# A change to a kernel

A Trainium2 kernel in Tile. Each change is traced through the code before it is run; then its result is given, and at the end why.

## The inputs

The reference program's inputs, by name, type and shape:

~~~text
x: float32 [4, 512, 128, 64]
L0_conv_ln_attn_g: float32 [8192]
L0_conv_ln_attn_b: float32 [8192]
L0_conv_ln_freq_g: float32 [8192]
L0_conv_ln_freq_b: float32 [8192]
L0_conv_ln_time_g: float32 [8192]
L0_conv_ln_time_b: float32 [8192]
L0_conv_Wk: float32 [8192, 64]
L0_conv_Wv: float32 [8192, 64]
L0_conv_Wr: float32 [8192, 64]
L0_conv_Wo: float32 [64, 8192]
L0_conv_w_decay: float32 [64]
L0_conv_freq_W: float32 [64, 64, 3]
L0_conv_freq_b: float32 [64]
L0_conv_time_W: float32 [8192, 1, 3]
L0_conv_time_b: float32 [8192]
L0_conv_time_ln_g: float32 [8192]
L0_conv_time_ln_b: float32 [8192]
L0_conv_ffn_W1: float32 [64, 256]
L0_conv_ffn_b1: float32 [256]
L0_conv_ffn_W2: float32 [256, 64]
L0_conv_ffn_b2: float32 [64]
L1_conv_w_real: float32 [64, 128, 128]
L1_conv_w_imag: float32 [64, 128, 128]
~~~

## The kernel

This version passes the check below. Parts that the changes do not touch are left out, as marked.

~~~python
from contextlib import ExitStack, nullcontext
import numpy as np
import concourse.bass as bass
import concourse.tile as tile
from concourse import mybir
from concourse.masks import make_identity
from concourse._compat import with_exitstack
F32 = mybir.dt.float32
AF = mybir.ActivationFunctionType
ALU = mybir.AluOpType
PSUM = bass.MemoryType.PSUM
DRAM = bass.MemoryType.DRAM
P = 128
T = 512
NF = 128
H = 64
D = NF * H
NCH = D // P
SL = 512
NS = D // SL
NPR = NCH // 2
NT = T // P
S = 64
FF = 4 * H
M = 128
KMA = 25
HALO = KMA // 2
TURN = 16
MODES = np.concatenate([np.arange(0, M, 4), np.arange(2, M, 4), np.arange(1, M, 2)])
IMAG = np.roll(MODES, H)
HALVES = np.arange(D).reshape(-1, 2, 2, 2, H)
HALVES[:, 1] = HALVES[:, 1, :, ::-1].copy()
HALVES = HALVES.reshape(D)
EPS = 1e-5
G1, B1, G2, B2, G3, B3, TB, G4, B4, W0, W1, W2 = range(12)
@with_exitstack
def conv_seq_kernel(
    ctx: ExitStack,
    tc: tile.TileContext,
    x: bass.AP,
# ... lines 41 to 50 left out
    fb2: bass.AP,
    wri: bass.AP,
    dftv: bass.AP,
    dftd: bass.AP,
    dfte: bass.AP,
    idfte: bass.AP,
    idfto: bass.AP,
    avg: bass.AP,
    avgh: bass.AP,
    out: bass.AP,
):
    B = x.shape[0]
    dram = ctx.enter_context(tc.tile_pool(name="dram", bufs=1, space=DRAM))
    x4 = [dram.tile([T, D], F32, tag=f"x4_{b}", name=f"x4_{b}") for b in range(B)]
    after = layer0(tc, dram, x, xt, vecs, wkvr, wo, wdec, wconv, fbias, w1, fb1, w2, fb2, x4)
    layer1(tc, x4, wri, dftv, dftd, dfte, idfte, idfto, avg, avgh, out, after)
@with_exitstack
def layer0(ctx, tc, dram, x, xt, vecs, wkvr, wo, wdec, wconv, fbias, w1, fb1, w2, fb2, x4):
    nc = tc.nc
    B = x.shape[0]
    x2d = [dram.tile([NCH, P, T], F32, tag=f"x2_{b}", name=f"x2_{b}") for b in range(B)]
    tod = [dram.tile([NCH, P, T], F32, tag=f"to_{b}", name=f"to_{b}") for b in range(B)]
    cgd = dram.tile([NCH, 2, P], F32, tag="cgd", name="cgd")
    decay = ctx.enter_context(tc.tile_pool(name="decay", bufs=1))
    fr = ctx.enter_context(tc.tile_pool(name="fr", bufs=3))
    wxp = ctx.enter_context(tc.tile_pool(name="wxp", bufs=2))
    const = ctx.enter_context(tc.tile_pool(name="const", bufs=1))
    bk = ctx.enter_context(tc.tile_pool(name="bk", bufs=2))
    rowp = ctx.enter_context(tc.tile_pool(name="rowp", bufs=1))
    tiny = ctx.enter_context(tc.tile_pool(name="tiny", bufs=2))
    ps_a = ctx.enter_context(tc.tile_pool(name="ps_a", bufs=1, space=PSUM))
    ps_c = ctx.enter_context(tc.tile_pool(name="ps_c", bufs=1, space=PSUM))
    ps_s = ctx.enter_context(tc.tile_pool(name="ps_s", bufs=1, space=PSUM))
    ps_m = ctx.enter_context(tc.tile_pool(name="ps_m", bufs=1, space=PSUM))
    ps_p = ctx.enter_context(tc.tile_pool(name="ps_p", bufs=1, space=PSUM))
    def two(pool, tag):
        return pool.tile([P, 2, SL], F32, tag=tag, name=tag)
    ident = const.tile([P, P], F32, name="ident")
    make_identity(nc, ident)
    mhalf = const.tile([P, NT], F32, name="mhalf")
    nc.gpsimd.memset(mhalf, -0.5)
    ones = const.tile([P, 32], F32, name="ones")
    nc.gpsimd.memset(ones, 1.0)
    pick = const.tile([P, 2], F32, name="pick")
    nc.gpsimd.memset(pick, 0.0)
    for q in range(4):
        nc.gpsimd.memset(pick[32 * q : 32 * q + 1, q % 2 : q % 2 + 1], 1.0 / D)
    onesd = const.tile([P, 1], F32, name="onesd")
    nc.gpsimd.memset(onesd, 1.0 / D)
    def load(name, src):
        t = const.tile(list(src.shape), F32, name=name)
        nc.scalar.dma_start(t, src)
        return t
    vec = load("vec", vecs)
# ... lines 105 to 111 left out
    sel = fr.tile([P, 2, 2, S], F32, name="sel", bufs=1)
# ... lines 113 to 117 left out
    decb = decay.tile([P, T], F32, name="decb")
    nc.vector.tensor_copy(decb, dec.to_broadcast([P, T]))
    cgs = [fr.tile([P, P], F32, name=f"cg{k}", bufs=1) for k in range(3)]
    for cg in cgs:
        nc.gpsimd.memset(cg, 0.0)
    at_one = const.tile([P, 2], F32, name="at_one")
    nc.vector.tensor_reduce(at_one[:, 0:1], ident.rearrange("p (q k) -> p q k", k=32)[:, :, 1], mybir.AxisListType.X, ALU.add)
    nc.vector.tensor_scalar(at_one[:, 1:2], at_one[:, 0:1], -1.0, 1.0, ALU.mult, ALU.add)
    cbias = const.tile([P, NCH], F32, name="cbias")
    tb_all = vec[:, TB, :]
    fix = vec[:, G3 : B3 + 1, :].rearrange("p k c -> p c k")
    AHEAD = 14
    halves = [slice(0, H), slice(H, P)]
    def neighbours(q, c):
        return (c - 1, q), (c + 1, 1 - q)
    def rows_of(q, d):
        return 1 - q if d < 0 else q
    def prepare():
        both = rowp.tile([P, SL], F32, tag="rg", name="both")[:, 0:P].rearrange("p (k c) -> p k c", k=2)
        pcs = two(ps_c, "c"), two(ps_m, "m")
        for k, v in ((0, G2), (1, B2)):
            for r in range(2):
                for q in range(2):
                    j = r if q == 0 else 1 - r
                    o, src = pcs[r][:, k, 0:NCH], vec[:, v, :]
                    at = slice(2 * q + j, NCH, 4)
                    nc.tensor.matmul(
                        o[:, at], lhsT=wc_sb[:, q, 0:P], rhs=src[:, at], start=q == 0, stop=True,
                        skip_group_check=True,
                    )
                for q in range(2):
                    j = r if q == 0 else 1 - r
                    for d, n in neighbours(q, 0):
                        first, last = 2 * q + j, 2 * q + j + NCH - 4
                        first, last = first + 4 * (first + d < 0), last - 4 * (last + d >= NCH)
                        qn = (first + d) // 2 % 2
                        rs = halves[rows_of(qn, d)]
                        nc.tensor.matmul(
                            pcs[r][halves[n], k, first : last + 1 : 4], lhsT=wc_sb[rs, qn, P:],
                            rhs=vec[rs, v, first + d : last + d + 1 : 4], start=False, stop=True,
                            skip_group_check=True,
                        )
        for r in range(2):
            for q in range(2):
                at = slice(2 * q + (r if q == 0 else 1 - r), NCH, 4)
                nc.vector.tensor_scalar_mul(both[:, 0, at], pcs[r][:, 0, at], -1.0)
                nc.vector.tensor_scalar(both[:, 1, at], pcs[r][:, 1, at], fb_sb, None, ALU.add)
# ... lines 165 to 167 left out
        cgt = rowp.tile([P, SL], F32, tag="state", name="cgt")[:, 0:P]
# ... lines 169 to 171 left out
        t012 = rowp.tile([P, SL], F32, tag="rg", name="t012")[:, 0 : 3 * NCH].rearrange("p (k c) -> p k c", k=3)
# ... lines 173 to 183 left out
    sums = {}
    def rsqrt(rs, var):
        nc.gpsimd.tensor_scalar(rs, var, EPS, None, ALU.add)
        nc.gpsimd.tensor_tensor(rs, rs, mhalf, ALU.pow)
    def cols(name):
        return tiny.tile([P, NT], F32, tag=name, name=name)
    def spread(ps, col):
        for t in range(NT):
            nc.tensor.matmul(
                ps[:, t * P : (t + 1) * P], lhsT=col[:, t : t + 1].to_broadcast([P, P]), rhs=ident,
                start=True, stop=True,
            )
    def add_up(st, i, pair, squares, first, last):
        for j in range(2):
            for k, src in ((0, pair), (1, squares)):
                q = 2 * j + k
                nc.tensor.matmul(
                    st[32 * q : 32 * q + 32, :], lhsT=ones, rhs=src[:, j, :],
                    start=first, stop=last,
                )
    def finish(st, bank, tag):
        s_sb = rowp.tile([P, SL], F32, tag="s", name="s_sb")
        nc.scalar.copy(s_sb, st)
        yield CHAIN
        pm = bank()
# ... lines 209 to 213 left out
        me = tiny.tile([P, NT, 2], F32, tag=f"me{tag}", name="me")
        nc.vector.tensor_copy(me.rearrange("p t k -> p (t k)"), pm[:, 0 : 2 * NT])
        return me[:, :, 0], me[:, :, 1]
    def moments(mean, square, tag):
        var, rs, mrs = cols(f"var{tag}"), cols(f"rs{tag}"), cols(f"mrs{tag}")
        nc.vector.tensor_tensor(var, mean, mean, ALU.mult)
        nc.vector.tensor_tensor(var, square, var, ALU.subtract)
        rsqrt(rs, var)
        nc.vector.tensor_tensor(mrs, mean, rs, ALU.mult)
        return rs, mrs
    def rows(bank, a, b, names):
        both = rowp.tile([P, 2, SL], F32, tag=names, name=names)
        for k, col in enumerate((a, b)):
            pb = bank()
            spread(pb, col)
            nc.scalar.copy(both[:, k, :], pb)
            yield CHAIN
        return both[:, 0, :], both[:, 1, :]
    def pair_of(row):
        return row.unsqueeze(1).to_broadcast([P, 2, SL])
    def load_x(b, i):
        xp = fr.tile([P, 2, SL], F32, tag="xp", name="xp")
        nc.sync.dma_start(xp, xt[b, 2 * i : 2 * i + 2].rearrange("c p t -> p c t"))
        return xp
    def spare(tag, n):
        if tag in ("wk", "wx"):
            return wxp.tile([P, 2, n], F32, tag=tag, name=tag, bufs=2 if tag == "wk" else 3)
        return fr.tile([P, 2, n], F32, tag=tag, name=tag, bufs=4 if tag == "z" else 3)
    def c_bank():
        return two(ps_c, "c")
    def of_a():
        return two(ps_a, "a")[:, 0, :]
    def of_p():
        return ps_p.tile([P, SL], F32, tag="p", name="p")
# ... lines 248 to 261 left out
    after = {"sync": []}
    def project(b):
        pa = two(ps_m, "m") if b == 1 else two(ps_a, "a")
        held[0] = b == 1
        if b == 0:
            psum_w = ps_p.tile([P, SL], F32, tag="p", name="psum_w")
        stt = rowp.tile([P, NT, NS, 6], F32, tag="stt", name="stt")
        def token_major(i, xk):
            s, h = i // 2, i % 2 * 2
            nc.sync.dma_start(
                xk, x[b, h * P : (h + 2) * P, s * SL : (s + 1) * SL].rearrange("(t p) d -> p t d", p=P)
            )
            return xk
        def statistics(i, xk):
            s, h = i // 2, i % 2 * 2
            for t in range(2):
                stats = nc.vector.bn_stats(stt[:, h + t, s, :], xk[:, t, :])
                if b > 1:
                    tc.keep_in_program_order(stats)
        def weights(i):
            if i < NPR:
                w = spare("wx", SL).rearrange("p k n -> p (k n)").rearrange("p (c s) -> p c s", c=4)
                nc.sync.dma_start(w, wkvr[2 * i : 2 * i + 4, :, 0 : 4 * S].rearrange("c p s -> p c s"))
                for k in range(2):
                    ws[i + k] = w[:, 2 * k : 2 * k + 2, :]
        def scale_weights(i, wq, pinned=False):
            for j in range(2):
                w = wq[:, j, 0 : 3 * S]
                scaled = nc.vector.tensor_scalar_mul(w, w, vec[:, G1, 2 * i + j : 2 * i + j + 1])
                if pinned:
                    tc.keep_in_program_order(scaled)
        ws, xps, xks = {}, {}, {}
# ... lines 294 to 343 left out
        kvrg = rowp.tile([P, 2, SL], F32, tag="kvrg", name="kvrg")
# ... lines 345 to 347 left out
    def scan(b):
        kvrg, stt, *left = projected.pop(b)
        bank = of_p if b == 1 else of_a
# ... lines 351 to 353 left out
        mv = tiny.tile([P, NT, 2], F32, tag="mv", name="mv")
# ... lines 355 to 361 left out
        if b == 0:
            psum_w, = left
            w_sb = rowp.tile([P, SL], F32, tag="rg", name="w_sb")
            nc.vector.tensor_copy(w_sb[0 : S + 2, 0 : 4 * S + 3], psum_w[0 : S + 2, 0 : 4 * S + 3])
            twice = rowp.tile([P, SL], F32, tag="state", name="twice")
# ... lines 367 to 380 left out
            gw = sums["gw"] = const.tile([P, 3], F32, name="gw")
            bw = sums["bw"] = const.tile([P, 3], F32, name="bw")
# ... lines 383 to 385 left out
            qo = sums["qo"] = const.tile([P, S + 1], F32, name="qo")
# ... lines 387 to 408 left out
        rg = rowp.tile([P, SL], F32, tag="rg", name="rg")
# ... lines 410 to 414 left out
        state = rowp.tile([P, SL], F32, tag="state", name="state")
        nc.vector.tensor_tensor_scan(state, decb, kv[:, 0, :], 0.0, ALU.mult, ALU.add)
        rst = rowp.tile([P, SL], F32, tag="rst", name="rst", bufs=2)
# ... lines 418 to 421 left out
        hs = rowp.tile([P, SL], F32, tag="rg", name="hs")
# ... lines 423 to 437 left out
    def attend_and_convolve(b):
# ... lines 439 to 441 left out
        if not whole:
            nc.vector.tensor_scalar(mb, mb, at_one[:, 1:2], at_one[:, 0:1], ALU.mult, ALU.add)
        x1s, zs, ws, waiting = {}, {}, {}, {}
        def attend(i):
            xp = load_x(b, i)
            wo_sb = fr.tile([P, P], F32, tag="wo", name="wo_sb")
# ... lines 448 to 454 left out
            x1 = x1s[i] = fr.tile([P, 2, SL], F32, tag="x1", name="x1")
            nc.vector.tensor_tensor(x1, at, xp, ALU.add)
            z = fr.tile([P, 2, SL], F32, tag="z", name="z", bufs=4)
# ... lines 458 to 462 left out
        def scaled(i):
            for j in range(2 * (not whole)):
                at = H * (j ^ i % 2)
                nc.sync.dma_start(cgs[i % 3][at : at + 2, :], cgd[2 * i + j])
            wcs = fr.tile([P, 2, P + H], F32, tag="wcs", name="wcs")
            for j in range(2):
                c = 2 * i + j
                ws[c] = wcs[:, j, :]
                nc.scalar.mul(wcs[:, j, :], wc_sb[:, i % 2, :], vec[:, G2, c : c + 1])
        def convolve(i):
            cv = c_bank() if i % 2 or held[0] else two(ps_m, "m")
            for j in range(2 * (not whole)):
                rs = halves[j ^ i % 2]
                for hs in halves:
                    nc.tensor.matmul(
                        cv[hs, j, :], lhsT=cgs[i % 3][rs, hs], rhs=mb[rs, :], start=True, stop=False
                    )
            def own(start):
                for j in range(2):
                    c = 2 * i + j
                    nc.tensor.matmul(cv[:, j, :], lhsT=ws[c][:, 0:P], rhs=zs[c], start=start, stop=True, skip_group_check=whole)
# ... lines 484 to 508 left out
            sq2 = bk.tile([P, 2, SL], F32, tag="sq", name="sq2")
# ... lines 510 to 516 left out
        for i in range(NPR + 3):
# ... lines 518 to 529 left out
            if i == 3:
                st = ps_s.tile([P, SL], F32, tag="s", name="st")
                free_s[0] = False
            if i > 2:
                add_up(st, i - 3, *waiting.pop(i - 3), i == 3, i == NPR + 2)
                yield 1.0
            if b == 0 and i >= NPR and i < NPR + 2:
# ... lines 537 to 540 left out
    def fetch(tag, src, b, i):
        t = bk.tile([P, 2, SL], F32, tag=tag, name=tag, bufs=3 if tag == "kx" else 2)
        last_fetch[0] = nc.sync.dma_start(t, src[b][2 * i : 2 * i + 2].rearrange("c p t -> p c t"))
        return t
    def normed(b, i, x2, xr, rb, mb, pinned=False):
        nc.sync.dma_start(x2, x2d[b][2 * i : 2 * i + 2].rearrange("c p t -> p c t"))
        first = nc.vector.tensor_tensor(xr, x2, pair_of(rb), ALU.mult)
        if pinned:
            tc.keep_in_program_order(first)
        nc.vector.tensor_tensor(xr, xr, pair_of(mb), ALU.subtract)
    def tapped(b, i, xr, to, pinned=False):
        for j in range(2):
            c = slice(2 * i + j, 2 * i + j + 1)
# ... lines 554 to 564 left out
        nc.gpsimd.dma_start(tod[b][cc].rearrange("c p t -> p c t"), to)
    def convolve_ahead(b, bank):
        rb, mb = yield from rows(bank, *carried[b], "rm3")
        ahead[b] = rb, mb
        for i in range(AHEAD):
            xr = spare("x1", SL)
            normed(b, i, xr, xr, rb, mb, True)
            yield
            tapped(b, i, xr, spare("z", SL), True)
            yield
    def convolve_time(b):
        bank = of_a if b == B - 1 else of_p
# ... lines 577 to 585 left out
        for k in range(n + 2):
            while waiting and waiting[0][0] == k - 2:
                add_up(st, 0, *waiting.pop(0)[1:], added == 0, added == NPR - 1)
                added += 1
            if k < n:
                if b == B - 1:
                    x2, xr, to, sq = spare("xp", SL), spare("x1", SL), spare("z", SL), two(bk, "sq")
                else:
                    x2 = bk.tile([P, 2, SL], F32, tag="kx", name="x2", bufs=3)
                    xr, to = two(bk, "kd"), bk.tile([P, 2, SL], F32, tag="k3", name="to", bufs=3)
                    sq = bk.tile([P, 2, SL], F32, tag="sq4", name="sq4", bufs=2)
                normed(b, made + k, x2, xr, rb, mb, made > 0 and k < 4)
                tapped(b, made + k, xr, to)
                nc.scalar.activation(sq, to, AF.Square)
                waiting.append((k, to, sq))
                i = k * made // n
                if i != (k + 1) * made // n:
                    to = fetch("kh", tod, b, i)
                    sq = bk.tile([P, 2, SL], F32, tag="mid", name="sq5", bufs=4)
                    nc.scalar.activation(sq, to, AF.Square)
                    waiting.append((k, to, sq))
            yield 7.0 * (NPR + 2) / (n + 2)
        mean, sq = yield from finish(st, bank, 4)
# ... lines 609 to 611 left out
    def residual(b, i):
        rb, mb = scale[b]
        x2 = fetch("kx", x2d, b, i)
        to = fetch("kh", tod, b, i)
        d = two(bk, "kd")
        nc.vector.tensor_tensor(d, to, pair_of(rb), ALU.mult)
        nc.vector.tensor_tensor(d, d, pair_of(mb), ALU.subtract)
        return x2, d
    def add_residual(b, i, x2, d):
        x3 = spare("z", SL) if b == B - 1 and i < 2 else bk.tile([P, 2, SL], F32, tag="k3", name="x3", bufs=3)
        for j in range(2):
            c = slice(2 * i + j, 2 * i + j + 1)
            tc.keep_in_program_order(nc.scalar.activation(
                d[:, j, :], d[:, j, :], AF.Identity, bias=vec[:, B4, c], scale=vec[:, G4, c]
            ))
        nc.vector.tensor_tensor(x3, d, x2, ALU.add)
        return x3
    def open_feed(b):
        last = b == B - 1
        scale[b] = yield from rows(of_a if last else of_p, *causal.pop(b), "rm3" if last else "rm4")
        opened[b] = {}
        for i in range(2):
            opened[b][i] = add_residual(b, i, *residual(b, i))
            yield CHAIN
    def feed_forward(b):
# ... lines 637 to 639 left out
        turn = [0]
# ... lines 641 to 643 left out
        def unit():
            turn[0] ^= 1
            return two(ps_m, "m") if turn[0] else c_bank()
        def widen(i, q):
# ... lines 648 to 655 left out
            mid = mids[i, q] = bk.tile([P, 2, SL], F32, tag="mid", name="mid", bufs=4)
# ... lines 657 to 659 left out
        def narrow(i, q):
            if q == 0:
                sums2[i] = of_p(), ps_s.tile([P, SL], F32, tag="s", name="pb")
# ... lines 663 to 669 left out
            if q < 3:
                return
            x3 = x3s.pop(i)
            if lag > 1:
                pair = spare("wx", SL)
                x4s[i] = [pair[:, j, :] for j in range(2)]
            else:
                x4s[i] = [bk.tile([P, SL], F32, tag="x4t", name="x4t", bufs=3) for _ in range(2)]
            for j, pa in enumerate(sums2.pop(i)):
                summed = nc.vector.scalar_tensor_tensor(x4s[i][j], pa, fb2_sb, x3[:, j, :], ALU.add, ALU.add)
            if i == NPR - 3:
                after["vector"] = summed.ins
        def store(i):
            pt = unit()
            for j, x4t in enumerate(x4s.pop(i)):
                for t in range(NT):
                    nc.tensor.transpose(pt[:, j, t * P : (t + 1) * P], x4t[:, t * P : (t + 1) * P], ident)
            s = i // 2
            if i % 2 == 0:
                obs[s] = bk.tile([P, NT, SL], F32, tag="ob", name="ob")
            o = obs[s][:, :, i % 2 * 2 * P : (i % 2 + 1) * 2 * P].rearrange("p t (j w) -> p j t w", j=2)
            pt = pt.rearrange("p j (t w) -> p j t w", t=NT)
            if i % 2:
                for h in range(2):
                    nc.scalar.copy(o[:, :, :, halves[1 - h]], pt[:, :, :, halves[h]])
                nc.gpsimd.dma_start(
                    x4[b][:, s * SL : (s + 1) * SL].rearrange("(t p) d -> p t d", p=P), obs.pop(s)
                )
            else:
                nc.scalar.copy(o, pt)
        early = None
        done = 0.0
# ... lines 702 to 704 left out
        for i in range(NPR + lag):
            if i >= lag:
                store(i - lag)
            for q in range(4):
                done += quarter
                if i < NPR:
# ... lines 711 to 714 left out
                    if i + 2 < NPR and q == 1:
                        coming = residual(b, i + 2)
                        if b == B - 1 and i % 4 == 2:
                            after["sync"].append(last_fetch[0].ins)
                    if i + 2 < NPR and q == 3:
                        x3s[i + 2] = add_residual(b, i + 2, *coming)
# ... lines 721 to 724 left out
                if q == 3 or narrowly:
                    yield done
                    done = 0.0
        feeding[0] = False
    CHAIN = 6.0
    BLOCKED = -1.0
    def run(b, stages):
        for stage, share in stages:
            for weight in stage(b):
                if weight == CHAIN or stage is attend_and_convolve:
                    narrowly.add((stage, b))
                elif weight != BLOCKED:
                    narrowly.discard((stage, b))
                yield BLOCKED if weight == BLOCKED else weight * share / whole[stage]
            narrowly.discard((stage, b))
    def in_turn(leads, *pairs):
        at, running = [0.0, 0.0], [None, None]
        def step(k):
            n = int(at[k])
            b, *stages = pairs[n][k]
            if running[k] is None:
                first = stages[0][0]
                if first in needed and b not in needed[first]:
                    return False
                running[k] = run(b, stages)
            share = next(running[k], None)
            if share == BLOCKED:
                return False
            if share is None:
                running[k] = None
# ... lines 755 to 757 left out
            return True
        while min(at) < len(pairs):
            n = int(at[0])
            lead = leads[n] + (leads[n + 1] - leads[n]) * (at[0] - n) if n < len(pairs) else 0.0
            k = 1 if at[1] < at[0] + lead else 0
            if at[k] >= len(pairs) or not step(k):
                step(1 - k)
    def nothing(b):
        yield 1.0
    J, Z, A, C, O, F = project, scan, attend_and_convolve, convolve_time, open_feed, feed_forward
# ... lines 768 to 774 left out
        for _ in project(0):
# ... lines 776 to 790 left out
def layer1(ctx, tc, x4, wri, dftv, dftd, dfte, idfte, idfto, avg, avgh, out, after):
    nc = tc.nc
    B = len(x4)
    CG = 4
    G = 2
    dft = ctx.enter_context(tc.tile_pool(name="dft", bufs=1))
    slabs = ctx.enter_context(tc.tile_pool(name="slabs", bufs=2))
    io = ctx.enter_context(tc.tile_pool(name="io", bufs=2))
    const = ctx.enter_context(tc.tile_pool(name="const1", bufs=1))
    spec = ctx.enter_context(tc.tile_pool(name="spec", bufs=1))
    ps = ctx.enter_context(tc.tile_pool(name="ps", bufs=4, space=PSUM))
    def load(pool, eng, name, src):
        t = pool.tile(list(src.shape), F32, name=name)
        eng.dma_start(t, src)
        return t
    dftv_sb = load(dft, nc.sync, "dftv_sb", dftv)
    dftd_sb = load(dft, nc.sync, "dftd_sb", dftd)
    dfte_sb = load(dft, nc.sync, "dfte_sb", dfte)
    idfte_sb = load(const, nc.scalar, "idfte_sb", idfte)
    idfto_sb = load(const, nc.scalar, "idfto_sb", idfto)
    avg_sb = load(const, nc.scalar, "avg_sb", avg)
    avgh_sb = load(const, nc.scalar, "avgh_sb", avgh)
    def bank(tag):
        return ps.tile([P, SL], F32, tag=tag, name=tag)
    def by_c(row):
        return row.rearrange("p (a c l) -> p a l c", c=H, l=2)
    def by_n(row):
        return row.rearrange("p (a l c) -> p a l c", c=H, l=2)
    def evacuate(i, dst, src):
        if i % 2:
            nc.scalar.copy(dst, src)
        else:
            nc.vector.tensor_copy(dst, src)
    def slab(b, s):
        xin = slabs.tile([P, NT, SL], F32, tag="big", name="xin", bufs=5)
        nc.sync.dma_start(
            xin, x4[b][:, s * SL : (s + 1) * SL].rearrange("(c p) d -> p c d", p=P)
        )
        return xin
    def shifted_slab(b, s):
        xin = slabs.tile([P, NT, SL], F32, tag="big", name="xin", bufs=5)
        c = slice(s * SL, (s + 1) * SL)
        nc.sync.dma_start(xin[TURN:P, 0, :], x4[b][0 : P - TURN, c])
        nc.sync.dma_start(xin[0:TURN, 0, :], x4[b][T - TURN : T, c])
        nc.sync.dma_start(xin[:, 1:NT, :], x4[b][P - TURN : T - TURN, c].rearrange("(c p) d -> p c d", p=P))
        return xin
    def behind(b, s, ins):
        return tc.issue_after(ins) if b == 0 and s < 5 else nullcontext()
    def transform(b, xf):
        for g in range(NS // 2):
            edge = io.tile([P, SL], F32, tag="edge", name="edge")
            uv, ev, pf = [], [], []
            for k in range(2):
                s = 2 * g + k
                c = slice(s * SL, (s + 1) * SL)
                with behind(b, s, after["sync"][min(s, 4) + 2]):
                    xin = shifted_slab(b, s)
                ends = xin[0 : 2 * TURN, 0, :]
                if k == 0:
                    first = ends
                with behind(b, s, after["scalar"]):
                    for q in (32,) if k == 0 else (H, H + 32):
                        nc.scalar.copy(edge[q : q + 2 * TURN, :], ends)
                u = io.tile([P, 2, SL], F32, tag="uv0", name="u")
                v = slabs.tile([P, 2, SL], F32, tag="uv1", name="v")
                with behind(b, s, after["vector"]):
                    nc.vector.tensor_tensor(v, xin[:, 0:2, :], xin[:, 2:4, :], ALU.subtract)
                nc.vector.tensor_tensor(u, xin[:, 0:2, :], xin[:, 2:4, :], ALU.add)
                t = io.tile([P, 2, SL], F32, tag="ev", name="ev")
                for i, op in enumerate((ALU.add, ALU.subtract)):
                    nc.vector.tensor_tensor(t[:, i, :], u[:, 0, :], u[:, 1, :], op)
                uv.append(v)
                ev.append(t)
                pf.append([bank("ab"[g % 2]), bank("ab"[g % 2])])
            for k in range(2):
                for i in range(2):
                    for r in range(2):
                        h = 1 - r
                        nc.tensor.matmul(
                            pf[k][r][h * H : (h + 1) * H, :], lhsT=dftd_sb[:, i, r, :], rhs=uv[k][:, i, :],
                            start=(i == 0), stop=False,
                        )
            for k in range(2):
                for i in range(2):
                    for r in range(2):
                        q = r * H + i * H // 2
                        nc.tensor.matmul(
                            pf[k][r][q : q + H // 2, :], lhsT=dftv_sb[:, i, r, :], rhs=ev[k][:, i, :],
                            start=True, stop=False,
                        )
            for k in range(2):
                for r in range(2):
                    at = slice(k * H + 32 * r, k * H + 32 * r + 2 * TURN)
                    for h in range(2):
                        hs = slice(h * H, (h + 1) * H)
                        nc.tensor.matmul(
                            pf[k][r][hs, :], lhsT=dfte_sb[at, hs], rhs=edge[at, :] if k + r else first,
                            start=False, stop=True,
                        )
            for k in range(2):
                s = 2 * g + k
                for r in range(2):
                    nc.scalar.copy(by_c(xf[:, r, s * SL : (s + 1) * SL]), by_n(pf[k][r]))
    def mix(xf):
        xc = xf.rearrange("p b r (a c l) -> p b r a c l", c=H, l=2)
        for g in range(H // CG):
            w = slabs.tile([P, CG, 2, 2, M], F32, tag="big", name="w", bufs=5)
            nc.sync.dma_start(w, wri[:, g * CG : (g + 1) * CG, :, :, :])
            w4 = w[:, :, 1, 0, :].rearrange("p c (n i m) -> p c n i m", n=2, i=2)[:, :, :, 0, :]
            for t in (w4, w[:, :, 1, 1, 0:H]):
                nc.gpsimd.tensor_scalar(t, t, -1.0, 0.0, ALU.mult, ALU.add)
            for q in range(CG // 2):
                c0 = g * CG + 2 * q
                py = [bank("b"), bank("b")]
                for r in range(2):
                    for j in range(2):
                        o = py[r][:, j * G * NF : (j + 1) * G * NF]
                        nc.tensor.matmul(
                            o, lhsT=w[:, 2 * q + j, 0, r, :], rhs=xc[:, :, 0, :, c0 + j, :], start=True,
                            stop=False,
                        )
                        nc.tensor.matmul(
                            o, lhsT=w[:, 2 * q + j, 1, r, :], rhs=xc[:, :, 1, :, c0 + j, :],
                            start=False, stop=True,
                        )
                for r in range(2):
                    for b in range(G):
                        evacuate(
                            b,
                            xc[:, b, r, :, c0 : c0 + 2, :],
                            py[r].rearrange("p (c b a l) -> p b a c l", c=2, b=G, l=2)[:, b],
                        )
    def invert(b, xf):
        halves = {}
        def waves(s):
            c = slice(s * SL, (s + 1) * SL)
            ev, od = [bank("a"), bank("a")], [bank("a"), bank("a")]
            for h in range(2):
                hs = slice(h * H, (h + 1) * H)
                nc.tensor.matmul(ev[h], lhsT=idfte_sb[hs, :], rhs=xf[hs, 0, c], start=True, stop=True)
            for i in range(2):
                nc.tensor.matmul(od[i], lhsT=idfto_sb[:, i, :], rhs=xf[:, 1, c], start=True, stop=True)
            even = io.tile([P, 2, SL], F32, tag="ev", name="even")
            two = io.tile([P, SL], F32, tag="even", name="two")
            nc.scalar.copy(two, ev[1])
            halves[s] = []
            for i, op in enumerate((ALU.add, ALU.subtract)):
                nc.vector.tensor_tensor(even[:, i, :], ev[0], two, op)
            for i in range(2):
                pm = (slabs if i else io).tile([P, 2, SL], F32, tag=f"uv{i}", name="pm")
                for k, op in enumerate((ALU.add, ALU.subtract)):
                    nc.vector.tensor_tensor(pm[:, k, :], even[:, i, :], od[i], op)
                halves[s].append(pm)
        def trends(s):
            c = slice(s * SL, (s + 1) * SL)
            xin = slab(b, s)
            halo = io.tile([P, SL], F32, tag="edge", name="halo")
            for j in range(NT):
                at = 32 * j
                if j > 0:
                    nc.sync.dma_start(halo[at : at + HALO, :], x4[b][j * P - HALO : j * P, c])
                    at += HALO
                if j + 1 < NT:
                    nc.sync.dma_start(halo[at : at + HALO, :], x4[b][(j + 1) * P : (j + 1) * P + HALO, c])
            po = [bank("b") for _ in range(NT)]
            for j in range(NT):
                nc.tensor.matmul(po[j], lhsT=avg_sb[:, j, :], rhs=xin[:, j, :], start=True, stop=False)
            for j in range(NT):
                at = slice(32 * j, 32 * j + (HALO if j in (0, NT - 1) else 2 * HALO))
                nc.tensor.matmul(po[j], lhsT=avgh_sb[at, :], rhs=halo[at, :], start=False, stop=True)
            pm = halves.pop(s)
            for j in range(NT):
                nc.vector.tensor_tensor(by_n(xin[:, j, :]), by_n(po[j]), by_c(pm[j % 2][:, j // 2, :]), ALU.add)
            nc.gpsimd.dma_start(out[b, :, c].rearrange("(c p) d -> p c d", p=P), xin)
        for s in range(NS + 1):
            if s < NS:
                waves(s)
            if s > 0:
                trends(s - 1)
    with tc.manual_schedule(engines={nc.tensor.engine}):
        for b0 in range(0, B, G):
            xf = spec.tile([P, G, 2, D], F32, tag="xf", name="xf")
            for b in range(G):
                transform(b0 + b, xf[:, b, :, :])
            mix(xf)
            for b in range(G):
                invert(b0 + b, xf[:, b, :, :])
def _constants():
    a = np.zeros((T, T))
    for t in range(T):
        for s in range(t - HALO, t + KMA - HALO):
            a[t, min(max(s, 0), T - 1)] += 1.0 / KMA
    around = np.zeros((T, T))
    for t in range(T):
        for s in range(t - HALO, t + KMA - HALO):
            around[t, s % T] += 1.0 / KMA
    k, n = MODES, np.arange(T)
    angle = 2.0 * np.pi * ((k[:, None] * n[None, :]) % T) / T
    waves = np.stack([np.cos(angle), -np.sin(angle)])
    dft = waves @ (np.eye(T) - around)
    at = np.concatenate([np.arange(T - TURN, T), np.arange(TURN)])
    edge = (waves @ (around - a))[:, :, at]
    dfte = np.stack([edge[0].T, np.roll(edge[1], H, axis=0).T])
    dft = np.roll(dft, TURN, axis=2)
    weight = np.where(k == 0, 1.0, 2.0)[:, None] / T
    idft = waves * weight
    idft[1, k == 0] = 0.0
    q = H // 2
    idfte = np.concatenate([idft[r, i : i + q, :P] for i in (0, q) for r in range(2)])
    idfto = np.concatenate([idft[r, H:, : T // 2] for r in range(2)])
    tiles = [slice(i * P, (i + 1) * P) for i in range(NT)]
    avg = np.stack([a[s, s].T for s in tiles], axis=1)
    avgh = np.zeros((NT, 32, P))
    for j, s in enumerate(tiles):
        at = [t for t in range(s.start - HALO, s.start) if t >= 0]
        at += [t for t in range(s.stop, s.stop + HALO) if t < T]
        avgh[j, : len(at)] = a[s][:, at].T
    c = {
        "dftv": dft[:, :H, :P].reshape(2, 2, H // 2, P).transpose(3, 1, 0, 2),
        "dftd": dft[:, H:, : T // 2].reshape(2, H, 2, P).transpose(3, 2, 0, 1),
        "dfte": np.concatenate([dfte.reshape(2 * 32, M)] * 2),
        "idfte": idfte,
        "idfto": idfto.reshape(M, 2, P),
        "avg": avg,
        "avgh": avgh.reshape(P, P),
    }
    return {n: v.astype(np.float32) for n, v in c.items()}
def _inputs(x, i):
    def cols(v):
        return v[HALVES].reshape(NCH, P).T
    time_w = i["time_W"].reshape(D, 3)
    vecs = [i[n] for n in ("ln_attn_g", "ln_attn_b", "ln_freq_g", "ln_freq_b", "ln_time_g")]
    vecs += [i[n] for n in ("ln_time_b", "time_b", "time_ln_g", "time_ln_b")]
    vecs += [time_w[:, k] for k in range(3)]
    wkvr = [i["Wk"], i["Wv"], i["Wr"], i["Wo"].T, i["ln_attn_g"][:, None], i["ln_attn_b"][:, None]]
    wo = i["Wo"][:, HALVES].reshape(S, NPR, 2, P).transpose(2, 0, 1, 3)
    taps = i["freq_W"].transpose(2, 1, 0)
    wconv = np.zeros((P, 2, 3 * H), np.float32)
    for q in range(2):
        for a in range(2):
            sa = slice((a ^ q) * H, (a ^ q) * H + H)
            for b in range(2):
                wconv[sa, q, (b ^ q) * H : (b ^ q) * H + H] = taps[a - b + 1]
            wconv[sa, q, 2 * H :] = taps[2 - 2 * a]
    planes = []
    for rows, parts in ((MODES, ("w_real", "w_imag")), (IMAG, ("w_imag", "w_real"))):
        w = [i[n][:, rows][..., MODES] for n in parts]
        planes += [[v[..., q : q + H // 2] for q in (0, H // 2) for v in w], [v[..., H:] for v in w]]
    wri = np.stack([np.concatenate(p, axis=2) for p in planes], axis=2)
    b = x.shape[0]
    a = {
        "x": x.reshape(b, T, D),
        "xt": x.reshape(b, T, D).transpose(0, 2, 1)[:, HALVES].reshape(b, NCH, P, T),
        "vecs": np.stack([cols(v) for v in vecs], axis=1),
        "wkvr": np.concatenate(wkvr, axis=1)[HALVES].reshape(NCH, P, 4 * S + 2),
        "wo": wo.reshape(P, NPR, P),
        "wdec": np.concatenate([i["w_decay"]] * 2)[:, None],
        "wconv": wconv,
        "fbias": np.concatenate([i["freq_b"]] * 2)[:, None],
        "w1": np.concatenate([i["ffn_W1"]] * 2, axis=0),
        "fb1": np.concatenate([i["ffn_b1"].reshape(4, H).T] * 2),
        "w2": np.concatenate([i["ffn_W2"].reshape(4, H, H).transpose(1, 0, 2)] * 2),
        "fb2": np.concatenate([i["ffn_b2"]] * 2)[:, None],
        "wri": wri.reshape(H, M, 2, 2, M).transpose(1, 0, 2, 3, 4),
        **_constants(),
    }
    return {n: np.ascontiguousarray(v) for n, v in a.items()}
def kernel(**inputs):
    import concourse.bacc as _bacc
    from concourse.bass_utils import run_bass_kernel_spmd as _run
    given = {n.split("_conv_", 1)[-1]: np.asarray(v) for n, v in inputs.items()}
    x = given.pop("x")
    arrays = _inputs(x, given)
    nc = _bacc.Bacc("TRN2", target_bir_lowering=False, num_devices=1)
    args = [nc.dram_tensor(f"in_{n}", v.shape, F32, kind="ExternalInput").ap() for n, v in arrays.items()]
    args.append(nc.dram_tensor("out_0", (x.shape[0], T, D), F32, kind="ExternalOutput").ap())
    with tile.TileContext(nc) as tc:
        conv_seq_kernel(tc, *args)
    r = _run(nc, [{f"in_{n}": v for n, v in arrays.items()}], core_ids=[0])
    return r.results[0]["out_0"].reshape(x.shape)
~~~

## The check

Each version is built for the chip and then run in the instruction-level simulator with its race detector on. The run must end, and the outputs must be finite and agree with the reference within bounds. A version can fail by a data race, a semaphore race, a deadlock, NaN or inf, wrong values, a read of memory that it has not written, or a refusal by the build. The simulator fills memory that was never written with NaN and refuses most reads of bytes that still belong to an earlier tile. Tile gives a tile its slot at its first write; tiles of one tag take their slots in the order in which the code first writes them, while other ready work may be reordered; a deadlock over slots is found when the kernel is built. The race detector takes semaphore waits and drains, with what follows from them, as order. Queue order serves between TensorE's matmuls and transposes, except in the row-tile case below; on another engine it does not order a compute instruction's write after an earlier compute instruction's read, whatever the distance. It also counts as data races, when nothing orders them, two engines on one PSUM bank and 32-partition quadrant, reads included; two matmuls from different row tiles of one tiling mode into one bank and quadrant; and two Pool instructions in which different Q7 cores both read or both write the same 16 partitions, the cores being counted from each operand's start partition. A wait on an engine's compute instruction covers its earlier compute instructions. Most reads of SBUF or PSUM bytes last written under another tensor's name are refused, padding included.

## Change 1, to the kernel above

~~~diff
--- before.py
+++ after.py
@@ -27,7 +27,6 @@
 HALO = KMA // 2
 TURN = 16
 MODES = np.concatenate([np.arange(0, M, 4), np.arange(2, M, 4), np.arange(1, M, 2)])
-IMAG = np.roll(MODES, H)
 HALVES = np.arange(D).reshape(-1, 2, 2, 2, H)
 HALVES[:, 1] = HALVES[:, 1, :, ::-1].copy()
 HALVES = HALVES.reshape(D)
@@ -798,7 +797,7 @@
     io = ctx.enter_context(tc.tile_pool(name="io", bufs=2))
     const = ctx.enter_context(tc.tile_pool(name="const1", bufs=1))
     spec = ctx.enter_context(tc.tile_pool(name="spec", bufs=1))
-    ps = ctx.enter_context(tc.tile_pool(name="ps", bufs=4, space=PSUM))
+    ps = ctx.enter_context(tc.tile_pool(name="ps", bufs=2, space=PSUM))
     def load(pool, eng, name, src):
         t = pool.tile(list(src.shape), F32, name=name)
         eng.dma_start(t, src)
@@ -810,17 +809,12 @@
     idfto_sb = load(const, nc.scalar, "idfto_sb", idfto)
     avg_sb = load(const, nc.scalar, "avg_sb", avg)
     avgh_sb = load(const, nc.scalar, "avgh_sb", avgh)
-    def bank(tag):
-        return ps.tile([P, SL], F32, tag=tag, name=tag)
+    def banks(tag):
+        return ps.tile([P, 2, SL], F32, tag=tag, name=tag)
     def by_c(row):
         return row.rearrange("p (a c l) -> p a l c", c=H, l=2)
     def by_n(row):
         return row.rearrange("p (a l c) -> p a l c", c=H, l=2)
-    def evacuate(i, dst, src):
-        if i % 2:
-            nc.scalar.copy(dst, src)
-        else:
-            nc.vector.tensor_copy(dst, src)
     def slab(b, s):
         xin = slabs.tile([P, NT, SL], F32, tag="big", name="xin", bufs=5)
         nc.sync.dma_start(
@@ -861,13 +855,13 @@
                     nc.vector.tensor_tensor(t[:, i, :], u[:, 0, :], u[:, 1, :], op)
                 uv.append(v)
                 ev.append(t)
-                pf.append([bank("ab"[g % 2]), bank("ab"[g % 2])])
+                pf.append(banks("ab"[g % 2]))
             for k in range(2):
                 for i in range(2):
                     for r in range(2):
                         h = 1 - r
                         nc.tensor.matmul(
-                            pf[k][r][h * H : (h + 1) * H, :], lhsT=dftd_sb[:, i, r, :], rhs=uv[k][:, i, :],
+                            pf[k][h * H : (h + 1) * H, r, :], lhsT=dftd_sb[:, i, r, :], rhs=uv[k][:, i, :],
                             start=(i == 0), stop=False,
                         )
             for k in range(2):
@@ -875,7 +869,7 @@
                     for r in range(2):
                         q = r * H + i * H // 2
                         nc.tensor.matmul(
-                            pf[k][r][q : q + H // 2, :], lhsT=dftv_sb[:, i, r, :], rhs=ev[k][:, i, :],
+                            pf[k][q : q + H // 2, r, :], lhsT=dftv_sb[:, i, r, :], rhs=ev[k][:, i, :],
                             start=True, stop=False,
                         )
             for k in range(2):
@@ -884,62 +878,102 @@
                     for h in range(2):
                         hs = slice(h * H, (h + 1) * H)
                         nc.tensor.matmul(
-                            pf[k][r][hs, :], lhsT=dfte_sb[at, hs], rhs=edge[at, :] if k + r else first,
+                            pf[k][hs, r, :], lhsT=dfte_sb[at, hs], rhs=edge[at, :] if k + r else first,
                             start=False, stop=True,
                         )
             for k in range(2):
                 s = 2 * g + k
-                for r in range(2):
-                    nc.scalar.copy(by_c(xf[:, r, s * SL : (s + 1) * SL]), by_n(pf[k][r]))
+                c = slice(s * SL, (s + 1) * SL)
+                nc.scalar.copy(by_c(xf[:, 0, c]), by_n(pf[k][:, 0, :]))
+                for h in range(2):
+                    rows, turned = slice(h * H, (h + 1) * H), slice((1 - h) * H, (2 - h) * H)
+                    nc.scalar.copy(by_c(xf[rows, 1, c]), by_n(pf[k][turned, 1, :]))
     def mix(xf):
-        xc = xf.rearrange("p b r (a c l) -> p b r a c l", c=H, l=2)
-        for g in range(H // CG):
-            w = slabs.tile([P, CG, 2, 2, M], F32, tag="big", name="w", bufs=5)
-            nc.sync.dma_start(w, wri[:, g * CG : (g + 1) * CG, :, :, :])
-            w4 = w[:, :, 1, 0, :].rearrange("p c (n i m) -> p c n i m", n=2, i=2)[:, :, :, 0, :]
-            for t in (w4, w[:, :, 1, 1, 0:H]):
-                nc.gpsimd.tensor_scalar(t, t, -1.0, 0.0, ALU.mult, ALU.add)
-            for q in range(CG // 2):
-                c0 = g * CG + 2 * q
-                py = [bank("b"), bank("b")]
-                for r in range(2):
-                    for j in range(2):
-                        o = py[r][:, j * G * NF : (j + 1) * G * NF]
+        NG = H // CG
+        xc = xf.rearrange("p r b (a c l) -> p r (b a) c l", c=H, l=2)
+        ws, ds, turns = {}, {}, {}
+        def by_a(block):
+            return block.rearrange("p k (c a l) -> p a (k c) l", c=2, l=2)
+        def channels(g):
+            return slice(g * CG, (g + 1) * CG)
+        def load_weights(g):
+            w = ws[g] = slabs.tile([P, 4, CG, M], F32, tag="big", name="w", bufs=5)
+            nc.sync.dma_start(w[:, 0:2], wri[:, g])
+            nc.gpsimd.tensor_tensor(w[:, 2], w[:, 0], w[:, 1], ALU.subtract)
+            nc.gpsimd.tensor_tensor(w[:, 3], w[:, 0], w[:, 1], ALU.add)
+        def differ(g):
+            d = ds[g] = slabs.tile([P, CG, G * NF // 2, 2], F32, tag="uv1", name="d")
+            c = channels(g)
+            nc.vector.tensor_tensor(d.rearrange("p c a l -> p a c l"), xc[:, 0, :, c, :], xc[:, 1, :, c, :], ALU.subtract)
+        def common(g):
+            w, d = ws[g], ds.pop(g)
+            pk = banks("a")
+            for c in range(CG):
+                nc.tensor.matmul(
+                    pk[:, c // 2, c % 2 * G * NF : (c % 2 + 1) * G * NF], lhsT=w[:, 1, c, :], rhs=d[:, c], start=True, stop=True
+                )
+            first = io.tile([P, 2, SL], F32, tag="uv0", name="first")
+            other = io.tile([P, 2, SL], F32, tag="ev", name="other")
+            q = H // 2
+            nc.scalar.copy(first, pk)
+            nc.scalar.copy(other[0:H], pk[H:P])
+            nc.scalar.copy(first[q:H], pk[0:q])
+            nc.scalar.copy(other[H : H + q], pk[q:H])
+            nc.vector.tensor_copy(other[H + q : P], pk[q:H])
+            turns[g] = first, other
+        def own(g):
+            w = ws.pop(g)
+            q = H // 2
+            parts = (((0, 0), (1, 0), (0, 2), (0, 3)), ((1, 2), (1, 3), (0, 1), (1, 1)))
+            py = [banks("b"), banks("b")]
+            for k in range(2):
+                for c in range(CG):
+                    for at, (r, m) in enumerate(parts[k]):
                         nc.tensor.matmul(
-                            o, lhsT=w[:, 2 * q + j, 0, r, :], rhs=xc[:, :, 0, :, c0 + j, :], start=True,
-                            stop=False,
+                            py[k][at * q : (at + 1) * q, c // 2, c % 2 * G * NF : (c % 2 + 1) * G * NF],
+                            lhsT=w[:, 2 + r, c, m * q : (m + 1) * q], rhs=xc[:, r, :, g * CG + c, :],
+                            start=True, stop=True,
                         )
-                        nc.tensor.matmul(
-                            o, lhsT=w[:, 2 * q + j, 1, r, :], rhs=xc[:, :, 1, :, c0 + j, :],
-                            start=False, stop=True,
-                        )
-                for r in range(2):
-                    for b in range(G):
-                        evacuate(
-                            b,
-                            xc[:, b, r, :, c0 : c0 + 2, :],
-                            py[r].rearrange("p (c b a l) -> p b a c l", c=2, b=G, l=2)[:, b],
-                        )
+            for k, turn in enumerate(turns.pop(g)):
+                nc.vector.tensor_tensor(xc[:, k, :, channels(g), :], by_a(py[k]), by_a(turn), ALU.add)
+        for g in range(3):
+            load_weights(g)
+        differ(0)
+        common(0)
+        differ(1)
+        for g in range(NG):
+            if g + 3 < NG:
+                load_weights(g + 3)
+            if g + 1 < NG:
+                common(g + 1)
+            if g + 2 < NG:
+                differ(g + 2)
+            own(g)
     def invert(b, xf):
         halves = {}
         def waves(s):
             c = slice(s * SL, (s + 1) * SL)
-            ev, od = [bank("a"), bank("a")], [bank("a"), bank("a")]
+            ev, od = banks("a"), banks("a")
+            rows = [slice(0, H), slice(H, P)]
             for h in range(2):
-                hs = slice(h * H, (h + 1) * H)
-                nc.tensor.matmul(ev[h], lhsT=idfte_sb[hs, :], rhs=xf[hs, 0, c], start=True, stop=True)
-            for i in range(2):
-                nc.tensor.matmul(od[i], lhsT=idfto_sb[:, i, :], rhs=xf[:, 1, c], start=True, stop=True)
+                nc.tensor.matmul(ev[:, h, :], lhsT=idfte_sb[rows[h], :], rhs=xf[rows[h], h, c], start=True, stop=True)
+            for k in range(2):
+                for i in range(2):
+                    r = i ^ k
+                    hs = rows[1 - r]
+                    nc.tensor.matmul(
+                        od[:, i, :], lhsT=idfto_sb[hs, i, :], rhs=xf[hs, r, c], start=k == 0, stop=k == 1
+                    )
             even = io.tile([P, 2, SL], F32, tag="ev", name="even")
             two = io.tile([P, SL], F32, tag="even", name="two")
-            nc.scalar.copy(two, ev[1])
+            nc.scalar.copy(two, ev[:, 1, :])
             halves[s] = []
             for i, op in enumerate((ALU.add, ALU.subtract)):
-                nc.vector.tensor_tensor(even[:, i, :], ev[0], two, op)
+                nc.vector.tensor_tensor(even[:, i, :], ev[:, 0, :], two, op)
             for i in range(2):
                 pm = (slabs if i else io).tile([P, 2, SL], F32, tag=f"uv{i}", name="pm")
                 for k, op in enumerate((ALU.add, ALU.subtract)):
-                    nc.vector.tensor_tensor(pm[:, k, :], even[:, i, :], od[i], op)
+                    nc.vector.tensor_tensor(pm[:, k, :], even[:, i, :], od[:, i, :], op)
                 halves[s].append(pm)
         def trends(s):
             c = slice(s * SL, (s + 1) * SL)
@@ -952,7 +986,8 @@
                     at += HALO
                 if j + 1 < NT:
                     nc.sync.dma_start(halo[at : at + HALO, :], x4[b][(j + 1) * P : (j + 1) * P + HALO, c])
-            po = [bank("b") for _ in range(NT)]
+            pairs = [banks("b"), banks("b")]
+            po = [pairs[j // 2][:, j % 2, :] for j in range(NT)]
             for j in range(NT):
                 nc.tensor.matmul(po[j], lhsT=avg_sb[:, j, :], rhs=xin[:, j, :], start=True, stop=False)
             for j in range(NT):
@@ -969,12 +1004,12 @@
                 trends(s - 1)
     with tc.manual_schedule(engines={nc.tensor.engine}):
         for b0 in range(0, B, G):
-            xf = spec.tile([P, G, 2, D], F32, tag="xf", name="xf")
+            xf = spec.tile([P, 2, G, D], F32, tag="xf", name="xf")
             for b in range(G):
-                transform(b0 + b, xf[:, b, :, :])
+                transform(b0 + b, xf[:, :, b, :])
             mix(xf)
             for b in range(G):
-                invert(b0 + b, xf[:, b, :, :])
+                invert(b0 + b, xf[:, :, b, :])
 def _constants():
     a = np.zeros((T, T))
     for t in range(T):
@@ -997,7 +1032,7 @@
     idft[1, k == 0] = 0.0
     q = H // 2
     idfte = np.concatenate([idft[r, i : i + q, :P] for i in (0, q) for r in range(2)])
-    idfto = np.concatenate([idft[r, H:, : T // 2] for r in range(2)])
+    idfto = np.concatenate([idft[r, H:, : T // 2] for r in (1, 0)])
     tiles = [slice(i * P, (i + 1) * P) for i in range(NT)]
     avg = np.stack([a[s, s].T for s in tiles], axis=1)
     avgh = np.zeros((NT, 32, P))
@@ -1032,11 +1067,7 @@
             for b in range(2):
                 wconv[sa, q, (b ^ q) * H : (b ^ q) * H + H] = taps[a - b + 1]
             wconv[sa, q, 2 * H :] = taps[2 - 2 * a]
-    planes = []
-    for rows, parts in ((MODES, ("w_real", "w_imag")), (IMAG, ("w_imag", "w_real"))):
-        w = [i[n][:, rows][..., MODES] for n in parts]
-        planes += [[v[..., q : q + H // 2] for q in (0, H // 2) for v in w], [v[..., H:] for v in w]]
-    wri = np.stack([np.concatenate(p, axis=2) for p in planes], axis=2)
+    wri = np.stack([i[n][:, MODES][..., MODES] for n in ("w_real", "w_imag")], axis=1)
     b = x.shape[0]
     a = {
         "x": x.reshape(b, T, D),
@@ -1051,7 +1082,7 @@
         "fb1": np.concatenate([i["ffn_b1"].reshape(4, H).T] * 2),
         "w2": np.concatenate([i["ffn_W2"].reshape(4, H, H).transpose(1, 0, 2)] * 2),
         "fb2": np.concatenate([i["ffn_b2"]] * 2)[:, None],
-        "wri": wri.reshape(H, M, 2, 2, M).transpose(1, 0, 2, 3, 4),
+        "wri": wri.reshape(H // 4, 4, 2, M, M).transpose(3, 0, 2, 1, 4),
         **_constants(),
     }
     return {n: np.ascontiguousarray(v) for n, v in a.items()}
~~~

### Trace

**1. Hunks.**
- `IMAG` is removed.
- `ps` becomes `bufs=2`, with two-bank tiles `banks(tag)` of `[P, 2, SL]`. `evacuate` is removed.
- `transform`: `pf[k]` is one tile with bank `r`. The copy of plane 1 swaps partition halves.
- `mix` is rewritten: `w` (tag `big`), `d` (`uv1`), `pk` (`a`), `first` (`uv0`), `other` (`ev`), `py` (`b`).
- `waves`: `ev` and `od` are two-bank tiles. Each `od` bank now takes two 64-row matmuls.
- `trends`: `po` is cut from two `b` tiles.
- `xf` becomes `[P, 2, G, D]`. `idfto` rows are swapped and `wri` is laid out anew.

The omitted lines lie in layer 0 and the kernel's signature; no hunk touches them.

**2. Space.** PSUM takes 2 tags × 2 slots × 2 banks = 8 banks, which is all there are. `w` is 4·4·128·4 = 8192 B, equal to `xin`. `d` is 4·128·2·4 = 4096 B, equal to `v`. `first` and `other` match `u` and `ev`. `xf` keeps its size, so SBUF does not grow.

**3. `transform`.** Do different row tiles meet in a bank? `at` starts at 0, 32, 64, 96 for (k, r) = (0,0), (0,1), (1,0), (1,1). Each pair writes its own bank `pf[k][:, r, :]`, and both `h` use the same `at`, so each bank sees one 32-row tile. In bank 1, `dftd` (odd modes) fills rows 0:64 and `dftv` fills rows 64:128. The `turned` copy moves the even modes to 0:64, so both planes of `xf` are in `MODES` order. ScalarE may read PSUM, and it is the only reader here.

**4. Shapes in `mix`.** `wri` is `[M, 16, 2, 4, M]`, so `wri[:, g]` is `[128, 2, 4, 128]` and fits `w[:, 0:2]`. In `xc`, a = 8192/128 = 64, and b steps 8192 = 64·128, so `(b a)` merges to 128. `rhs=xc[:, r, :, g * CG + c, :]` has 256 columns, equal to `G * NF`. In `by_a`, 512 = 2·128·2, and k steps 512 = 2·256, so `(k c)` merges to 4. The final add has one PSUM input, `py[k]`, which is legal. The Pool instructions touch SBUF only, and every operand starts at partition 0, so each core keeps its own 16 partitions.

**5. Values in `mix`.** `pk` = wi·(xr − xi), `w[:, 2]` = wr − wi and `w[:, 3]` = wr + wi.
- r = 0 gives xr(wr − wi) + pk = xr·wr − xi·wi, the real part.
- r = 1 gives xi(wr + wi) + pk = xi·wr + xr·wi, the imaginary part.

`parts[0]` needs the `pk` quarters 0, 0, 2, 3. `first` is `pk` with `first[q:H]` overwritten from `pk[0:q]`, which is that order. `parts[1]` needs 2, 3, 1, 1. `other[0:H]` comes from `pk[H:P]`, and the two copies of `pk[q:H]` fill 64:96 and 96:128, so the repeated source is intended. All 128 rows of both tiles are written before `own` reads them. Every matmul in `common` and `own` has `start=True, stop=True`, so the cleared written-bits harm no sum. The adds into `xc` follow all 32 matmuls of `own(g)` and touch only `channels(g)`.

**6. Two engines on `pk`.** `nc.scalar.copy(other[H : H + q], pk[q:H])` and `nc.vector.tensor_copy(other[H + q : P], pk[q:H])` read quadrant 1 of the same banks. Is that a collision? Both accesses lie within one tensor, and Tile's bank tracker serializes same-bank pairs of two engines within a tensor. The two writes to `first[q:H]` are a write-after-write that Tile also tracks. Neither pair is left unordered.

**7. Slots in `mix`.**
- At g = 0, `w` 0 to 3 are live, 4 of 5 slots.
- `d(0)` is freed by the matmuls of `common(0)`, before `differ(2)` needs a slot.
- `first` and `other` of groups 0 and 1 fill both slots. `common(2)`, in trip 1, follows `own(0)`, whose adds free group 0.
- `own` takes both `b` slots and frees them by its own adds.
- At g = 7 the pattern is the same with groups 7, 8, 9 and weights up to 10. At g = 15 only `own(15)` runs.

No tile waits on work that the code places later.

**8. Values in `waves`.** `ev[:, 0]` reads `xf[0:64, 0]`, real and imaginary quarter 0. `ev[:, 1]` reads `xf[64:128, 1]`, real and imaginary quarter 1. Both match the rows of `idfte`. `idfto` now holds the imaginary odd modes in rows 0:64 and the real ones in rows 64:128. r = 0 reads `xf[64:128, 0]` (real quarters 2, 3), and r = 1 reads `xf[0:64, 1]` (imaginary quarters 2, 3). The sums agree with the old single matmul. `ev` uses row tile 0 for bank 0 and row tile 64 for bank 1, with no overlap.

**9. Row tiles in `od`.** The loop sets `r = i ^ k` and `hs = rows[1 - r]`:

| k | i | r | operand rows | output | start |
|---|---|---|---|---|---|
| 0 | 0 | 0 | 64:128 | `od[:, 0, :]` | True |
| 0 | 1 | 1 | 0:64 | `od[:, 1, :]` | True |
| 1 | 0 | 1 | 0:64 | `od[:, 0, :]` | False |
| 1 | 1 | 0 | 64:128 | `od[:, 1, :]` | False |

All four contract over 64 rows into 128 output partitions, so they share one tiling mode. Bank 0 of `od` is written from row tile 64 and then from row tile 0, on all four quadrants. Bank 1 gets the reverse order.

Does anything order the first against the third? Tile gives two TensorE instructions queue order only, and the check does not accept queue order across row tiles. The Trainium skill, "PSUM — Partial Sum Buffer", states that different row tiles may not access one bank at the same time and that software must synchronise them.

Could a wait for an operand supply the order? The third matmul needs `idfto_sb` and `xf`. Their writers are the load and the adds of `mix`, and neither follows the first matmul. The readers of `od` come only after the fourth. The interleaving puts one matmul between the pair, which is neither a semaphore wait nor a drain. `manual_schedule` fixes the issue order and nothing more. The old code used one 128-row matmul for each `od[i]` and so had no such pair. The two writes to each bank are unordered, already in `waves(0)` of batch 0.

**10. `trends` and slots in `invert`.** `po[0..3]` are four distinct banks. Each takes one 128-row matmul and one `avgh` matmul from its own row tile `32 * j`, which is a different tiling mode. `ev` and `od` fill both `a` slots and are freed by the VectorE adds of the same `waves(s)`. ScalarE reads bank 1 of `ev` and VectorE reads bank 0. These places hold.

**11. Weighing.** Space, shapes, slots and arithmetic hold, so the build should succeed. The least certain operands there are the 64-partition shifted ScalarE copies out of PSUM, for which the Trainium skill does not say more than that ScalarE reads PSUM. `transform` and `mix` should run clean. The fault of step 9 arises on every schedule, at the third `od` matmul of the first `waves`. The forecast is a data race between two row tiles on one PSUM bank.

Verdict before the run: it fails with a data race (chance of passing: 12 in 100).

### Result

The version failed with a data race.

~~~text
PsumBankConflict: PSUM bank conflict (core 0): PE WRITE(a_21172) and the earlier PE WRITE(a_21172) both use PSUM bank 2, partitions 0-31, and nothing orders them: the earlier instruction is PE instruction #9576 and engine PE is only synchronized with PE instructions through #9573. PSUM collision: two Tensor Engine matmuls from different row tiles (stationary operands at SBUF partitions 64 and 0, tiling mode 64x128) write the same PSUM bank quadrant (partitions 0-127 and 0-127) without ordering. The PE array runs different row tiles of one tiling mode concurrently; on trn2 this is NRT error 1004 (PSUM_COLLISION) at 4 or more fp32 columns per matmul and silently wrong sums at 1-2 columns.
Prior Instruction I-21175 :  PE Matmult out=[dt.float32@a_21172_set:[[1024, 128], [1, 512]]] in=[dt.float32@xf_19378_set+2097152:[[32768, 64], [1, 512]], dt.float32@idfto_sb_19370_set+16384:[[256, 64], [1, 128]]] start_tensor_calc=True stop_tensor_calc=False tile_size=(64, 128) tile_position=(64, 0) 
Current Instruction I-21177 :  PE Matmult out=[dt.float32@a_21172_set:[[1024, 128], [1, 512]]] in=[dt.float32@xf_19378_set+16384:[[32768, 64], [1, 512]], dt.float32@idfto_sb_19370_set:[[256, 64], [1, 128]]] start_tensor_calc=False stop_tensor_calc=True tile_size=(64, 128) tile_position=(0, 0) 
~~~

## Trying a fix

Step 9 found this fault: PE #9576, row tile 0, follows I-21175, row tile 64, into `a_21172`, bank 2, ordered only through #9573. A repair must give each `od` bank one row tile; storing all odd modes in plane 1, where `mix` places its results, permits 128-row matmuls.

~~~diff
--- before.py
+++ after.py
@@ -916,14 +916,15 @@
             other = io.tile([P, 2, SL], F32, tag="ev", name="other")
             q = H // 2
-            nc.scalar.copy(first, pk)
+            nc.scalar.copy(first[0:q], pk[0:q])
+            nc.scalar.copy(first[q:H], pk[0:q])
             nc.scalar.copy(other[0:H], pk[H:P])
-            nc.scalar.copy(first[q:H], pk[0:q])
-            nc.scalar.copy(other[H : H + q], pk[q:H])
-            nc.vector.tensor_copy(other[H + q : P], pk[q:H])
+            nc.scalar.copy(other[H:P], pk[H:P])
+            nc.scalar.copy(first[H : H + q], pk[q:H])
+            nc.vector.tensor_copy(first[H + q : P], pk[q:H])
             turns[g] = first, other
         def own(g):
             w = ws.pop(g)
             q = H // 2
-            parts = (((0, 0), (1, 0), (0, 2), (0, 3)), ((1, 2), (1, 3), (0, 1), (1, 1)))
+            parts = (((0, 0), (1, 0), (0, 1), (1, 1)), ((1, 2), (1, 3), (0, 2), (0, 3)))
             py = [banks("b"), banks("b")]
             for k in range(2):
@@ -957,12 +958,7 @@
             rows = [slice(0, H), slice(H, P)]
             for h in range(2):
-                nc.tensor.matmul(ev[:, h, :], lhsT=idfte_sb[rows[h], :], rhs=xf[rows[h], h, c], start=True, stop=True)
-            for k in range(2):
-                for i in range(2):
-                    r = i ^ k
-                    hs = rows[1 - r]
-                    nc.tensor.matmul(
-                        od[:, i, :], lhsT=idfto_sb[hs, i, :], rhs=xf[hs, r, c], start=k == 0, stop=k == 1
-                    )
+                nc.tensor.matmul(ev[:, h, :], lhsT=idfte_sb[rows[h], :], rhs=xf[rows[h], 0, c], start=True, stop=True)
+            for i in range(2):
+                nc.tensor.matmul(od[:, i, :], lhsT=idfto_sb[:, i, :], rhs=xf[:, 1, c], start=True, stop=True)
             even = io.tile([P, 2, SL], F32, tag="ev", name="even")
             two = io.tile([P, SL], F32, tag="even", name="two")
~~~

Each `od` bank now gets one 128-row matmul, so no second row tile meets it. Plane 0 holds quarters real 0, imaginary 0, real 1, imaginary 1, matching `idfte`; plane 1 holds imaginary 2, 3, real 2, 3, matching `idfto`. The `pk` copies supply 0, 0, 1, 1 and 2, 3, 2, 3. Space and slots stay as they were. The remaining risk is a later fault in `trends` or the second batch pair, hidden until now. Chance of passing: 88 in 100.

The patched version passed the check.

The pass confirms that each `od` bank can take one 128-row matmul, with matching values; the patched version was not run on a chip. It cures the fault and adds no order, but gives up the split `od` and spends a sixth copy from `pk` per group. The try's "PE #9576, row tile 0, follows I-21175" is wrong: #9576 is I-21175 itself, from row tile 64. Its "must give each `od` bank one row tile" is too strict: a wait or drain between the two matmuls would also have ordered them. No hunk was tested alone.

## Why change 1 failed

The rule stands in the message and in the Trainium skill, "PSUM — Partial Sum Buffer": different row tiles of one tiling mode must not write one bank and quadrant unsynchronised. Before the change, one 128-row matmul filled each `od` bank. A chip may be harmed: that page reports error 1004 from 4 fp32 columns, and these matmuls write 512 (not run on a chip).

The trace in hindsight. Step 9 decided it and holds: its table gives the first and third `od` matmuls, the pair that the message reports.

The results settle two doubts for the simulator only. The partition-shifted ScalarE copies of step 11 built and ran, and ScalarE and VectorE still both read `pk[q:H]` in the patched version, as in step 6, without a report. Step 6 rested on Tile's behaviour rather than on a printed line. The reverse pair on `od[:, 1, :]` was not reported, as the first run stopped before it; the patched version has no such pair.

The three products of step 5 now agree with the reference, in the patched layout. The original order of quarters in steps 5 and 8 recounts correctly but was never compared with the reference.

To carry over. When a 128-row matmul is split into two accumulating 64-row matmuls, list each one's operand start partition and output bank. Two row tiles of one tiling mode on the same bank and quadrant need a semaphore wait or a drain between them, and placing another matmul there is neither.
